# A change to a kernel

A Trainium2 kernel in Tile for eight cores. Each change is traced through the code before it is run; then its result is given, and at the end why.

## The inputs

From the reference program:

~~~python
kernel_name = 'mk_early_fusion_d1_tok_img1024_r4_4797b3'
~~~

The reference program's inputs, by name, type and shape, before any split over the cores:

~~~text
x: bfloat16 [16, 3, 96, 96]
txt: bfloat16 [16, 128, 256]
L0_tok_W_lin: bfloat16 [256, 768]
L0_tok_b_lin: bfloat16 [256]
L0_tok_class_token: bfloat16 [1, 1, 256]
L0_tok_position_embeddings: bfloat16 [1, 37, 256]
L0_attn_Wq: bfloat16 [256, 256]
L0_attn_Wk: bfloat16 [256, 64]
L0_attn_Wv: bfloat16 [256, 64]
L0_attn_Wo: bfloat16 [256, 256]
L0_ffn_w1: bfloat16 [1024, 256]
L0_ffn_conv_w: bfloat16 [1024, 1, 3]
L0_ffn_conv_b: bfloat16 [1024]
L0_ffn_w2: bfloat16 [256, 1024]
~~~

## The kernel

This version passes the check below.

~~~python
import numpy as np
import concourse.bass as bass
import concourse.tile as tile
from concourse import mybir
from concourse.kernels.custom_comms.operand import get_peer_info
from concourse.libnrt import PhysicalAddress
from concourse.replica_groups import logical_to_physical_core_id
F32 = mybir.dt.float32
BF = mybir.dt.bfloat16
F16 = mybir.dt.float16
ALU = mybir.AluOpType
ACTF = mybir.ActivationFunctionType
AX = mybir.AxisListType
T, W, HD = 165, 166, 16
M16 = 1536.0
LN_EPS = 1e-5
K0, NK = (0, 52), (116, 114)
NQ = 84
NEG = -1.0e30
def input_shard_spec():
    ax = ("core_a", "core_b", "hbm")
    return {"x": (ax, None, None, None), "txt": (ax, None, None)}
def _tables():
    p = np.arange(128)
    d = p % 16
    f = 1.0 / 10000.0 ** ((2 * (d // 2)) / 16.0)
    t = np.arange(W)
    ang = (t[None, :].astype(np.float32) * f[:, None].astype(np.float32)).astype(np.float64)
    c = np.cos(ang)
    s = np.sin(ang) * np.where(d % 2 == 0, -1.0, 1.0)[:, None]
    hi = (p % 32) >= 16
    tq = 0.25 * np.where(hi[:, None], s, c)
    rope = np.stack([tq, c, s], axis=1).astype(np.float16)
    cst = np.zeros((128, 128 + 76 + 2 * NQ), np.float32)
    cst[:, 0:128] = np.eye(128)
    for b in range(2):
        for j in range(37):
            cst[j, 128 + 39 * b + j] = 1
            cst[37 if j == 0 else 38, 128 + 39 * b + j] = 1
    for i in range(2):
        k = K0[i] + np.arange(128)[:, None]
        q = NQ * i + np.arange(NQ)[None, :]
        cst[:, 204 + NQ * i : 204 + NQ * i + NQ] = np.where((np.abs(k - q) <= 32) & (k < T), 0.0, NEG)
    return rope, cst
def bc(ap, axis, n):
    a = ap.unsqueeze(axis)
    shp = list(a.shape)
    shp[axis] = n
    return a.to_broadcast(shp)
def kernel(tc, ins, outs):
    import ml_dtypes
    nc = tc.nc
    V, S, G, PE, SY = nc.vector, nc.scalar, nc.gpsimd, nc.tensor, nc.sync
    out = outs[0]
    rope_np, cst_np = _tables()
    rope_d = nc.inline_tensor(rope_np, name="c_rope")
    cst_d = nc.inline_tensor(cst_np.astype(ml_dtypes.bfloat16), name="c_cst")
    x, txt = ins["x"], ins["txt"]
    wl, bl = ins["L0_tok_W_lin"], ins["L0_tok_b_lin"]
    cls, pos = ins["L0_tok_class_token"], ins["L0_tok_position_embeddings"]
    wq, wk, wv, wo = (ins["L0_attn_W" + c] for c in "qkvo")
    w1, cw, cb, w2 = (ins["L0_ffn_" + n] for n in ("w1", "conv_w", "conv_b", "w2"))
    with (
        tc.sbuf_pool(name="cst", bufs=1) as cp,
        tc.sbuf_pool(name="wk", bufs=2) as wp,
        tc.psum_pool(name="ps", bufs=2) as pp,
    ):
        def T_(shape, dt, name):
            return cp.tile(shape, dt, name=name)
        def two(ap):
            return ap[:, :].rearrange("(n p) f -> p n f", p=128)
        txt_sb = T_([128, 2, 256], BF, "txt_sb")
        wk_sb = T_([128, 2, 64], BF, "wk_sb")
        wq_sb = T_([128, 2, 256], BF, "wq_sb")
        wv_sb = T_([128, 2, 64], BF, "wv_sb")
        wo_sb = T_([128, 2, 256], BF, "wo_sb")
        cst = T_([128, 204 + 2 * NQ], BF, "cst")
        rope = T_([128, 3, W], F16, "rope")
        x_sb = T_([64, 36 * 96], BF, "x_sb")
        wl_sb = T_([128, 2, 768], BF, "wl_sb")
        pcb = T_([39, 256], BF, "pcb")
        w1_sb = T_([128, 8, 256], BF, "w1_sb")
        w2_sb = T_([128, 2, 1024], BF, "w2_sb")
        cwb = T_([128, 1024, 3], BF, "cwb")
        cbr = T_([1, 1024], BF, "cbr")
        xsrc = x[:, :, :, :].rearrange("b c (hp py) w -> py (b c hp) w", py=16)
        xdst = x_sb[:].rearrange("p (r w) -> p r w", w=96)
        def ld_x(eng, s):
            eng.dma_start(out=xdst[16 * s : 16 * s + 16, :, 0 : 96 - 2 * s], in_=xsrc[:, :, 2 * s : 96])
        SY.dma_start(out=txt_sb[:], in_=txt[:, :, :].rearrange("b t d -> t b d"))
        S.dma_start(out=wk_sb[:], in_=two(wk))
        SY.dma_start(out=wq_sb[:], in_=two(wq))
        S.dma_start(out=cst[:], in_=cst_d[:, :])
        SY.dma_start(out=wl_sb[:], in_=two(wl))
        S.dma_start(out=rope[:], in_=rope_d[:, :, :])
        ld_x(SY, 0)
        ld_x(SY, 1)
        ld_x(SY, 2)
        ld_x(SY, 3)
        SY.dma_start(out=wv_sb[:], in_=two(wv))
        SY.dma_start(out=pcb[0:37, :], in_=pos[0, :, :])
        SY.dma_start(out=pcb[37:38, :], in_=cls[0, :, :])
        SY.dma_start(out=pcb[38:39, :], in_=bl[:].unsqueeze(0))
        SY.dma_start(out=w1_sb[:], in_=w1[:, :].rearrange("(n p) d -> p n d", p=128))
        SY.dma_start(out=w2_sb[:], in_=two(w2))
        SY.dma_start(out=cwb[:], in_=cw[:, :, :].rearrange("h o t -> (o h) t").partition_broadcast(128))
        SY.dma_start(out=wo_sb[:], in_=two(wo))
        SY.dma_start(out=cbr[:], in_=cb[:].unsqueeze(0))
        ident = cst[:, 0:128]
        sel = cst[0:39, 128:204]
        recv = T_([128, 3, 8, 256], BF, "recv")
        neghalf = T_([128, 2], F32, "neghalf")
        G.memset(neghalf[:], -0.5)
        pT = T_([128, 3, 2, 76], BF, "pT")
        V.memset(pT[:], 0.0)
        onesf = T_([128, 128], F32, "onesf")
        V.memset(onesf[:], 1.0)
        ones1 = T_([1, 128], BF, "ones1")
        V.memset(ones1[:], 1.0)
        m16 = T_([128, 1], F32, "m16")
        V.memset(m16[:], -M16)
        v_sb = T_([128, 4, 4, 17], BF, "v_sb")
        V.memset(v_sb[:], 1.0)
        xT = T_([128, 2, 2, W], BF, "xT")
        V.memset(xT[:, :, :, 165:166], 0.0)
        qe = T_([128, 4, 2 * W + 4], BF, "qe")
        V.memset(qe[:], 0.0)
        ks = T_([128, 2, W], BF, "ks")
        V.memset(ks[:], 0.0)
        x2A = [T_([128, 2, 130], BF, f"x2A{j}") for j in range(2)]
        x2C = T_([128, 2, 78], BF, "x2C")
        ctxA = [T_([128, 2, 128], BF, f"ctxA{j}") for j in range(2)]
        ctxC = T_([128, 2, 76], BF, "ctxC")
        P = [T_([128, 16 * NQ + 44], BF, f"P{j}") for j in range(4)]
        for t_ in P:
            V.memset(t_[:, 16 * NQ :], 0.0)
        for t_ in (*x2A, x2C, ctxC):
            V.memset(t_[:], 0.0)
        V.memset(recv[:].rearrange("p a b c -> p (a b c)").bitcast(F32), 0.0)
        def stats(src, n, mv, j):
            st = wp.tile([128, 6], F32, name="st", tag="st", bufs=3)
            V.bn_stats(out=st[:n], in_=src)
            V.bn_aggr(out=mv[:n, j], in_=st[:n])
        def rstd_of(mv, n, w):
            ve = wp.tile([128, 2], F32, name="ve", tag="ve", bufs=3)
            V.tensor_scalar_add(ve[:n, :w], mv[:n, 0:w, 1], LN_EPS)
            rs = wp.tile([128, 2], F32, name="rs", tag="rs", bufs=3)
            G.tensor_tensor(out=rs[:n, :w], in0=ve[:n, :w], in1=neghalf[:n, :w], op=ALU.pow)
            return rs
        def to_T(xn, n, nm):
            ps = pp.tile([128, 2, 128], BF, name="tp" + nm, tag="t")
            for c in range(2):
                PE.transpose(ps[:, c, 0:n], xn[:n, 128 * c : 128 * c + 128], ident[:n, :n])
            return ps
        mvt = T_([128, 2, 2], F32, "mvt")
        for b in range(2):
            stats(txt_sb[:, b], 128, mvt, b)
        rst = rstd_of(mvt, 128, 2)
        for b in range(2):
            xn = wp.tile([128, 256], BF, name="xn", tag="xn")
            V.tensor_scalar(xn[:], txt_sb[:, b], mvt[:, b, 0:1], rst[:, b : b + 1], ALU.subtract, ALU.mult)
            ps = to_T(xn, 128, "a")
            S.copy(out=xT[:, :, b, 37:165], in_=ps[:])
        wqe = T_([128, 2, 4, 4, 2, 16], BF, "wqe")
        wke = T_([128, 2, 2, 4, 2, 16], BF, "wke")
        for c in range(2):
            k_ = wk_sb[:, c].rearrange("p (g d) -> p g d", g=4)
            for s in range(2):
                V.tensor_copy(out=wke[:, c, 0, :, s], in_=k_)
                for par in range(2):
                    V.tensor_copy(out=wke[:, c, 1, :, s, par::2], in_=k_[:, :, 1 - par :: 2])
        for c in range(2):
            o = wqe[:, c].rearrange("p r g s d -> p g r s d")
            i_ = wq_sb[:, c].rearrange("p (g r d) -> p g r d", g=4, r=4)
            G.tensor_copy(out=o[:, :, :, 0], in_=i_)
            for par in range(2):
                G.tensor_copy(out=o[:, :, :, 1, par::2], in_=i_[:, :, :, 1 - par :: 2])
        def qkv(t0, n):
            xin = [xT[:, c, :, t0 : t0 + n] for c in range(2)]
            kps = pp.tile([128, 2, 2, n], F32, name="kps", tag="o")
            for m in range(2):
                for c in range(2):
                    PE.matmul(kps[:, m], lhsT=wke[:, c, m], rhs=xin[c], start=(c == 0), stop=(c == 1))
            kt = wp.tile([128, 2, 2, n], F32, name=f"kt{t0}")
            V.tensor_mul(kt[:], kps[:], bc(rope[:, 1:3, t0 : t0 + n], 2, 2))
            V.tensor_add(ks[:, :, t0 : t0 + n], kt[:, 0], kt[:, 1])
            nr = 512 // (2 * n) if n > 64 else 4
            for r0 in range(0, 4, nr):
                qps = pp.tile([128, nr, 2, n], F32, name="qps", tag="o")
                for r in range(nr):
                    for c in range(2):
                        PE.matmul(qps[:, r], lhsT=wqe[:, c, r0 + r], rhs=xin[c], start=(c == 0), stop=(c == 1))
                qo = qe[:, r0 : r0 + nr, 0 : 2 * W].rearrange("p r (b t) -> p r b t", b=2)[:, :, :, t0 : t0 + n]
                V.tensor_mul(qo, qps[:], bc(bc(rope[:, 0, t0 : t0 + n], 1, 2), 1, nr))
        def vproj(i):
            nk = NK[i]
            vps = pp.tile([128, 2, 64], F32, name="vps", tag="o")
            for b in range(2):
                for c in range(2):
                    PE.matmul(vps[:nk, b], lhsT=xT[:, c, b, K0[i] : K0[i] + nk], rhs=wv_sb[:, c], start=(c == 0), stop=(c == 1))
            S.copy(out=v_sb[:nk, i::2, :, 0:16], in_=vps[:nk].rearrange("p b (g d) -> p b g d", g=4))
        qkv(37, 128)
        vproj(1)
        xv = x_sb[:].rearrange("k (b c t p) -> k b c t p", b=2, c=3, p=16)
        pv = pT[:].rearrange("k c p (b t) -> k b c t p", b=2) if False else None
        for hf in range(2):
            for b in range(2):
                o = pT[64 * hf : 64 * hf + 64, :, :, 39 * b + 1 : 39 * b + 37].rearrange("k c p t -> k c t p")
                i_ = xv[:, b, :, :, 8 * hf : 8 * hf + 2]
                (S.copy if hf else V.tensor_copy)(out=o, in_=i_)
        wlT = T_([128, 3, 2, 256], BF, "wlT")
        wlp = T_([128, 2, 3, 2, 8, 16], BF, "wlp")
        for dt in range(2):
            src = wl_sb[:, dt].rearrange("d (c y s p) -> d c p s y", c=3, y=16, s=8)
            for c in range(3):
                (V.tensor_copy if dt else S.copy)(out=wlp[:, dt, c], in_=src[:, c])
        for c in range(3):
            ps = pp.tile([128, 2, 256], BF, name="wlps", tag="t")
            for px in range(2):
                for dt in range(2):
                    PE.transpose(ps[:, px, 128 * dt : 128 * dt + 128], wlp[:, dt, c, px].rearrange("d s y -> d (s y)"), ident)
            S.copy(out=wlT[:, c], in_=ps[:])
        tok = pp.tile([76, 256], F32, name="tok", tag="o")
        for j in range(6):
            PE.matmul(tok[:], lhsT=pT[:, j // 2, j % 2], rhs=wlT[:, j // 2, j % 2], start=(j == 0), stop=False)
        PE.matmul(tok[:], lhsT=sel, rhs=pcb[:], start=False, stop=True)
        himg = T_([76, 256], F32, "himg")
        mvc = T_([128, 1, 2], F32, "mvc")
        S.copy(out=himg[:], in_=tok[:])
        stats(tok[:], 76, mvc, 0)
        rsc = rstd_of(mvc, 76, 1)
        xn = wp.tile([128, 256], BF, name="xn", tag="xn")
        V.tensor_scalar(xn[:76], tok[:], mvc[:76, 0, 0:1], rsc[:76, 0:1], ALU.subtract, ALU.mult)
        ps = to_T(xn, 76, "c")
        for b in range(2):
            S.copy(out=xT[:, :, b, 0:37], in_=ps[:, :, 39 * b : 39 * b + 37])
        rcall = T_([128, 4, 16], F32, "rcall")
        V.memset(rcall[:], 1.0)
        def attn(b, i):
            blk = 2 * b + i
            nk = NK[i]
            nq = NQ - 2 * i
            qc = W * b + NQ * i
            Pb = P[blk]
            for gp in range(2):
                sp = pp.tile([128, 2, 512], F32, name="sp", tag="s")
                for gg in range(2):
                    PE.matmul(
                        sp[:nk, gg, 0 : 4 * NQ].rearrange("p (r q) -> p r q", r=4),
                        lhsT=cst[:nk, 0:nk], rhs=bc(cst[:nk, 204 + NQ * i : 204 + NQ * i + NQ], 1, 4),
                        start=True, stop=False,
                    )
                for gg in range(2):
                    g = 2 * gp + gg
                    PE.matmul(
                        sp[:nk, gg, 0 : 4 * NQ].rearrange("p (r q) -> p r q", r=4),
                        lhsT=ks[32 * g : 32 * g + 32, b, K0[i] : K0[i] + nk],
                        rhs=qe[32 * g : 32 * g + 32, :, qc : qc + NQ],
                        start=False, stop=True,
                    )
                S.activation(
                    out=Pb[:nk, 8 * NQ * gp : 8 * NQ * gp + 8 * NQ].rearrange("p (g x) -> p g x", g=2),
                    in_=sp[:nk, :, 0 : 4 * NQ], func=ACTF.Exp,
                )
            po = pp.tile([128, 16, 17], F32, name="po", tag="o")
            for h in range(16):
                PE.matmul(po[:, h], lhsT=Pb[:nk, NQ * h : NQ * h + 128], rhs=v_sb[:nk, blk, h // 4], start=True, stop=True)
            V.reciprocal(rcall[:nq, blk], po[:nq, :, 16])
            cx = wp.tile([NQ, 16, 16], BF, name="cx", tag="cx")
            V.tensor_mul(cx[:nq], po[:nq, :, 0:16], bc(rcall[:nq, blk], 2, 16))
            ps = pp.tile([128, 2, NQ], BF, name="cps", tag="t")
            for c in range(2):
                PE.transpose(ps[:, c, :nq], cx[:nq, 8 * c : 8 * c + 8].rearrange("p h d -> p (h d)"), ident[:nq, :nq])
            if i == 0:
                S.copy(out=ctxA[b][:, :, 0:47], in_=ps[:, :, 37:84])
                S.copy(out=ctxC[:, :, 39 * b : 39 * b + 37], in_=ps[:, :, 0:37])
            else:
                S.copy(out=ctxA[b][:, :, 47:128], in_=ps[:, :, 0:81])
        attn(0, 1)
        qkv(0, 37)
        vproj(0)
        attn(1, 1)
        attn(0, 0)
        attn(1, 0)
        ident16 = T_([128, 128], F16, "ident16")
        G.tensor_copy(out=ident16[:], in_=ident)
        cwp = T_([128, 3, 1024], BF, "cwp")
        for tp in range(3):
            G.tensor_copy(out=cwp[:, tp], in_=cwb[:, :, tp])
        sums = T_([128, 2, 4], F32, "sums")
        junk = T_([128, 512], BF, "junk")
        for j, wsb in enumerate((w1_sb, w2_sb)):
            wf = wsb[:].rearrange("p n d -> p (n d)")
            for k in range(4):
                S.activation(out=junk[:], in_=wf[:, 512 * k : 512 * k + 512], func=ACTF.Abs, accum_out=sums[:, j, k : k + 1])
        mps = pp.tile([128, 8], F32, name="mps", tag="t")
        PE.matmul(mps[:], lhsT=onesf[:], rhs=sums[:].rearrange("p a b -> p (a b)"), start=True, stop=True)
        mw = T_([128, 2], F32, "mw")
        V.tensor_reduce(mw[:], mps[:].rearrange("p (a b) -> p a b", a=2), AX.X, ALU.add)
        V.tensor_scalar(mw[:], mw[:], 1.0 / 262144.0, 1e-5, ALU.mult, ALU.max)
        imw = T_([128, 2], F32, "imw")
        V.reciprocal(imw[:], mw[:])
        mwq = T_([128, 2], F32, "mwq")
        V.tensor_scalar_mul(mwq[:], mw[:], 1.0 / 127.0)
        w1T = T_([128, 2, 3, 1024], BF, "w1T")
        w2T = T_([128, 8, 256], BF, "w2T")
        tern1 = T_([128, 8, 256], F16, "tern1")
        tern2 = T_([128, 2, 1024], F16, "tern2")
        for j, (wsb, tern) in enumerate(((w1_sb, tern1), (w2_sb, tern2))):
            wf = wsb[:].rearrange("p n d -> p (n d)")
            tf = tern[:].rearrange("p n d -> p (n d)")
            V.tensor_scalar(tf, wf, imw[:, j : j + 1], M16, ALU.mult, ALU.add)
            V.tensor_scalar(tf, tf, M16 - 1.0, M16 + 1.0, ALU.max, ALU.min)
        w1t = T_([128, 2, 1024], BF, "w1t")
        for c in range(2):
            ps = pp.tile([128, 1024], F16, name="w1ps", tag="t")
            for n in range(8):
                PE.transpose(ps[:, 128 * n : 128 * n + 128], tern1[:, n, 128 * c : 128 * c + 128], ident16[:])
            S.activation(out=w1t[:, c], in_=ps[:], func=ACTF.Identity, bias=m16[:])
            for tp in range(3):
                (G if tp == 2 and c == 0 else V).tensor_mul(w1T[:, c, tp], w1t[:, c], cwp[:, tp])
        for hh in range(2):
            ps = pp.tile([128, 4, 256], F16, name="w2ps", tag="t")
            for n4 in range(4):
                n = 4 * hh + n4
                for c in range(2):
                    PE.transpose(ps[:, n4, 128 * c : 128 * c + 128], tern2[:, c, 128 * n : 128 * n + 128], ident16[:])
            S.activation(out=w2T[:, 4 * hh : 4 * hh + 4], in_=ps[:], func=ACTF.Identity, bias=m16[:])
        h1 = {}
        sizes = (128, 128, 76)
        for i in range(3):
            n = sizes[i]
            ps = pp.tile([128, 256], F32, name="wops", tag="o")
            if i < 2:
                PE.matmul(ps[:n], lhsT=ident, rhs=txt_sb[:, i], start=True, stop=False)
            for c in range(2):
                l = ctxA[i][:, c] if i < 2 else ctxC[:, c]
                PE.matmul(ps[:n], lhsT=l, rhs=wo_sb[:, c], start=(c == 0 and i == 2), stop=(c == 1))
            h = T_([128, 256], F32, f"h1_{i}")
            if i < 2:
                S.copy(out=h[:], in_=ps[:])
                hs_ = ps
            else:
                V.tensor_add(h[:n], ps[:n], himg[:])
                hs_ = h
            h1[i] = h
            mv = wp.tile([128, 1, 2], F32, name="mv", tag="mv", bufs=3)
            stats(hs_[:n], n, mv, 0)
            rs = rstd_of(mv, n, 1)
            hc = wp.tile([128, 256], F32, name="hc", tag="hc", bufs=3)
            V.tensor_scalar(hc[:n], hs_[:n], mv[:n, 0, 0:1], None, ALU.subtract)
            am = wp.tile([128, 1], F32, name="am", tag="am", bufs=3)
            V.tensor_reduce(am[:n], hc[:n], AX.X, ALU.max, apply_absolute_value=True)
            a = wp.tile([128, 1], F32, name="a", tag="a", bufs=3)
            V.tensor_scalar(a[:n], am[:n], rs[:n, 0:1], 1e-5, ALU.mult, ALU.max)
            iv = wp.tile([128, 1], F32, name="iv", tag="iv", bufs=3)
            V.reciprocal(iv[:n], a[:n])
            V.tensor_scalar(iv[:n], iv[:n], rs[:n, 0:1], 127.0, ALU.mult, ALU.mult)
            dq = wp.tile([128, 1], F32, name="dq", tag="dq", bufs=3)
            V.tensor_mul(dq[:n], a[:n], mwq[:n, 0:1])
            qf = wp.tile([128, 256], F16, name="qf", tag="qf")
            V.tensor_scalar(qf[:n], hc[:n], iv[:n], M16, ALU.mult, ALU.add)
            xq = wp.tile([128, 256], BF, name="xq", tag="xq")
            V.tensor_scalar(xq[:n], qf[:n], M16, dq[:n], ALU.subtract, ALU.mult)
            ps = to_T(xq, n, "b")
            if i < 2:
                S.copy(out=x2A[i][:, :, 1:129], in_=ps[:])
                V.tensor_copy(out=x2C[:, :, 39 * i + 38 : 39 * i + 39], in_=ps[:, :, 0:1])
            else:
                for b in range(2):
                    V.tensor_copy(out=x2A[b][:, :, 0:1], in_=ps[:, :, 39 * b + 36 : 39 * b + 37])
                    S.copy(out=x2C[:, :, 39 * b + 1 : 39 * b + 38], in_=ps[:, :, 39 * b : 39 * b + 37])
        res = [T_([128, 256], BF, f"res{i}") for i in range(3)]
        ov = out[:, :, :].rearrange("(r b) t d -> b t r d", b=2)
        def ffn(i):
            n = sizes[i]
            hp = pp.tile([128, 1024], F32, name="hp", tag="s")
            am = wp.tile([128, 2], F32, name="am2", tag="am2", bufs=3)
            sl = wp.tile([128, 1024], F32, name="sl", tag="sl")
            for hf in range(2):
                o = hp[:n, 512 * hf : 512 * hf + 512]
                hs = slice(512 * hf, 512 * hf + 512)
                PE.matmul(o, lhsT=ones1[:, :n], rhs=cbr[:, hs], start=True, stop=False)
                for tp in range(3):
                    for c in range(2):
                        l = (x2A[i] if i < 2 else x2C)[:, c, tp : tp + n]
                        PE.matmul(o, lhsT=l, rhs=w1T[:, c, tp, hs], start=False, stop=(tp == 2 and c == 1))
                S.activation(out=sl[:n, hs], in_=o, func=ACTF.Silu)
                V.tensor_reduce(am[:n, hf : hf + 1], sl[:n, hs], AX.X, ALU.max, apply_absolute_value=True)
            a = wp.tile([128, 1], F32, name="a2", tag="a2", bufs=3)
            V.tensor_scalar(a[:n], am[:n, 0:1], am[:n, 1:2], 1e-5, ALU.max, ALU.max)
            iv = wp.tile([128, 1], F32, name="iv2", tag="iv2", bufs=3)
            V.reciprocal(iv[:n], a[:n])
            V.tensor_scalar_mul(iv[:n], iv[:n], 127.0)
            dq = wp.tile([128, 1], F32, name="dq2", tag="dq2", bufs=3)
            V.tensor_mul(dq[:n], a[:n], mwq[:n, 1:2])
            q2 = wp.tile([128, 1024], F16, name="q2", tag="q2")
            q2T = wp.tile([128, 8, 128], BF, name="q2T", tag="q2T")
            fo = pp.tile([128, 256], F32, name="fo", tag="o")
            for hf in range(2):
                hs = slice(512 * hf, 512 * hf + 512)
                V.tensor_scalar(q2[:n, hs], sl[:n, hs], iv[:n], M16, ALU.mult, ALU.add)
                ps = pp.tile([128, 4, 128], F16, name="q2ps", tag="t")
                for k in range(4):
                    PE.transpose(ps[:, k, :n], q2[:n, 512 * hf + 128 * k : 512 * hf + 128 * k + 128], ident16[:n, :n])
                if hf == 0:
                    S.activation(out=q2T[:, 0:4, :n], in_=ps[:, :, :n], func=ACTF.Identity, bias=m16[:])
                else:
                    V.tensor_scalar_sub(q2T[:, 4:8, :n], ps[:, :, :n], M16)
            for k in range(8):
                PE.matmul(fo[:n], lhsT=q2T[:, k, :n], rhs=w2T[:, k], start=(k == 0), stop=(k == 7))
            V.scalar_tensor_tensor(res[i][:n], fo[:n], dq[:n], h1[i][:n], ALU.mult, ALU.add)
        with tc.collective(replica_groups=[list(range(8))], shared_outs=[recv[:]], sems=3) as cc:
            for i in range(3):
                n = sizes[i]
                ffn(i)
                for arm in tc.SwitchCoreId([mybir.EngineType.Pool]):
                    rank = arm.logical % 8
                    base = arm.logical - rank
                    def phys(r):
                        return PhysicalAddress.from_phys(
                            logical_to_physical_core_id(base + r, arm.node_id_4), node_id=arm.node_id_4
                        )
                    if rank == 0:
                        if i == 0:
                            cc.wait_entry_barrier(synchronizes=[recv[:]])
                        inc = sum(bin(get_peer_info(phys(r), phys(0)).peer_dma_mask).count("1") for r in range(1, 8))
                        cc.wait_inc(cc.sems[i], inc, acquire=[recv[:, i]])
                    else:
                        peer = get_peer_info(arm.pa, phys(0))
                        cc.remote_dma(
                            recv[:n, i, rank], res[i][:n],
                            remote_sem=cc.sems[i], pid=peer.peer_pid, routing_id=peer.peer_routing_id,
                            dma_engine_mask=peer.peer_dma_mask,
                        )
                if i < 2:
                    S.dma_start(out=ov[i, 37:165, 0], in_=res[i][:])
                    SY.dma_start(out=ov[i, 37:165, 1:8], in_=recv[:, i, 1:8])
                else:
                    for b in range(2):
                        S.dma_start(out=ov[b, 0:37, 0], in_=res[2][39 * b : 39 * b + 37])
                        SY.dma_start(out=ov[b, 0:37, 1:8], in_=recv[39 * b : 39 * b + 37, 2, 1:8])
~~~

## The check

Each version is built for the chip and then run in the instruction-level simulator with its race detector on. The run must end, and the outputs must be finite and agree with the reference within bounds. A version can fail by a data race, a semaphore race, a deadlock, NaN or inf, wrong values, a read of memory that it has not written, or a refusal by the build. The simulator fills memory that was never written with NaN and refuses most reads of bytes that still belong to an earlier tile. Tile gives a tile its slot at its first write; tiles of one tag take their slots in the order in which the code first writes them, while other ready work may be reordered; a deadlock over slots is found when the kernel is built.

## Change 1, to the kernel above

~~~diff
--- before.py
+++ after.py
@@ -93,50 +93,57 @@
         S.dma_start(out=cst[:], in_=cst_d[:, :])
         SY.dma_start(out=wl_sb[:], in_=two(wl))
         S.dma_start(out=rope[:], in_=rope_d[:, :, :])
-        ld_x(SY, 0)
-        ld_x(SY, 1)
-        ld_x(SY, 2)
-        ld_x(SY, 3)
+        for s_ in range(4):
+            ld_x(SY, s_)
         SY.dma_start(out=wv_sb[:], in_=two(wv))
         SY.dma_start(out=pcb[0:37, :], in_=pos[0, :, :])
         SY.dma_start(out=pcb[37:38, :], in_=cls[0, :, :])
         SY.dma_start(out=pcb[38:39, :], in_=bl[:].unsqueeze(0))
         SY.dma_start(out=w1_sb[:], in_=w1[:, :].rearrange("(n p) d -> p n d", p=128))
-        SY.dma_start(out=w2_sb[:], in_=two(w2))
         SY.dma_start(out=cwb[:], in_=cw[:, :, :].rearrange("h o t -> (o h) t").partition_broadcast(128))
         SY.dma_start(out=wo_sb[:], in_=two(wo))
         SY.dma_start(out=cbr[:], in_=cb[:].unsqueeze(0))
+        SY.dma_start(out=w2_sb[:], in_=two(w2))
         ident = cst[:, 0:128]
         sel = cst[0:39, 128:204]
         recv = T_([128, 3, 8, 256], BF, "recv")
         neghalf = T_([128, 2], F32, "neghalf")
-        G.memset(neghalf[:], -0.5)
         pT = T_([128, 3, 2, 76], BF, "pT")
-        V.memset(pT[:], 0.0)
-        onesf = T_([128, 128], F32, "onesf")
-        V.memset(onesf[:], 1.0)
-        ones1 = T_([1, 128], BF, "ones1")
-        V.memset(ones1[:], 1.0)
+        onesb = T_([128, 128], BF, "onesb")
+        zb = T_([128, 512], BF, "zb")
         m16 = T_([128, 1], F32, "m16")
-        V.memset(m16[:], -M16)
         v_sb = T_([128, 4, 4, 17], BF, "v_sb")
-        V.memset(v_sb[:], 1.0)
         xT = T_([128, 2, 2, W], BF, "xT")
-        V.memset(xT[:, :, :, 165:166], 0.0)
         qe = T_([128, 4, 2 * W + 4], BF, "qe")
-        V.memset(qe[:], 0.0)
         ks = T_([128, 2, W], BF, "ks")
-        V.memset(ks[:], 0.0)
         x2A = [T_([128, 2, 130], BF, f"x2A{j}") for j in range(2)]
         x2C = T_([128, 2, 78], BF, "x2C")
         ctxA = [T_([128, 2, 128], BF, f"ctxA{j}") for j in range(2)]
         ctxC = T_([128, 2, 76], BF, "ctxC")
         P = [T_([128, 16 * NQ + 44], BF, f"P{j}") for j in range(4)]
-        for t_ in P:
-            V.memset(t_[:, 16 * NQ :], 0.0)
-        for t_ in (*x2A, x2C, ctxC):
-            V.memset(t_[:], 0.0)
-        V.memset(recv[:].rearrange("p a b c -> p (a b c)").bitcast(F32), 0.0)
+        rcall = T_([128, 4, 16], F32, "rcall")
+        ident16 = T_([128, 128], F16, "ident16")
+        wqe = T_([128, 2, 4, 4, 2, 16], BF, "wqe")
+        wke = T_([128, 2, 2, 4, 2, 16], BF, "wke")
+        wlT = T_([128, 3, 2, 256], BF, "wlT")
+        wlp = T_([128, 2, 3, 2, 8, 16], BF, "wlp")
+        himg = T_([76, 256], F32, "himg")
+        mvt = T_([128, 2, 2], F32, "mvt")
+        mvc = T_([128, 1, 2], F32, "mvc")
+        cwp = T_([128, 3, 1024], BF, "cwp")
+        wabs = T_([128, 2, 2048], BF, "wabs")
+        sums = T_([128, 2], F32, "sums")
+        junk = T_([128, 512], BF, "junk")
+        mw = T_([128, 2], F32, "mw")
+        imw = T_([128, 2], F32, "imw")
+        mwq = T_([128, 2], F32, "mwq")
+        w1T = T_([128, 2, 3, 1024], BF, "w1T")
+        w2T = T_([128, 8, 256], BF, "w2T")
+        tern1 = T_([128, 8, 256], F16, "tern1")
+        tern2 = T_([128, 2, 1024], F16, "tern2")
+        w1t = T_([128, 2, 1024], BF, "w1t")
+        sizes = (128, 128, 76)
+        h1 = [T_([128, 256], F32, f"h1_{i}") for i in range(3)]
         def stats(src, n, mv, j):
             st = wp.tile([128, 6], F32, name="st", tag="st", bufs=3)
             V.bn_stats(out=st[:n], in_=src)
@@ -152,46 +159,35 @@
             for c in range(2):
                 PE.transpose(ps[:, c, 0:n], xn[:n, 128 * c : 128 * c + 128], ident[:n, :n])
             return ps
-        mvt = T_([128, 2, 2], F32, "mvt")
-        for b in range(2):
-            stats(txt_sb[:, b], 128, mvt, b)
-        rst = rstd_of(mvt, 128, 2)
-        for b in range(2):
+        def ln_apply(src, n, mean, rstd, nm):
             xn = wp.tile([128, 256], BF, name="xn", tag="xn")
-            V.tensor_scalar(xn[:], txt_sb[:, b], mvt[:, b, 0:1], rst[:, b : b + 1], ALU.subtract, ALU.mult)
-            ps = to_T(xn, 128, "a")
-            S.copy(out=xT[:, :, b, 37:165], in_=ps[:])
-        wqe = T_([128, 2, 4, 4, 2, 16], BF, "wqe")
-        wke = T_([128, 2, 2, 4, 2, 16], BF, "wke")
-        for c in range(2):
-            k_ = wk_sb[:, c].rearrange("p (g d) -> p g d", g=4)
-            for s in range(2):
-                V.tensor_copy(out=wke[:, c, 0, :, s], in_=k_)
-                for par in range(2):
-                    V.tensor_copy(out=wke[:, c, 1, :, s, par::2], in_=k_[:, :, 1 - par :: 2])
-        for c in range(2):
-            o = wqe[:, c].rearrange("p r g s d -> p g r s d")
-            i_ = wq_sb[:, c].rearrange("p (g r d) -> p g r d", g=4, r=4)
-            G.tensor_copy(out=o[:, :, :, 0], in_=i_)
-            for par in range(2):
-                G.tensor_copy(out=o[:, :, :, 1, par::2], in_=i_[:, :, :, 1 - par :: 2])
-        def qkv(t0, n):
-            xin = [xT[:, c, :, t0 : t0 + n] for c in range(2)]
+            V.tensor_scalar(xn[:n], src, mean, rstd, ALU.subtract, ALU.mult)
+            return to_T(xn, n, nm)
+        def warm(k, w=512):
+            for _ in range(k):
+                ps = pp.tile([128, 512], F32, name="wps", tag="t")
+                PE.matmul(ps[:, :w], lhsT=onesb[:], rhs=zb[:, :w], start=True, stop=True)
+        xin = {}
+        def k_mm(t0, n):
+            xin[t0] = [xT[:, c, :, t0 : t0 + n] for c in range(2)]
             kps = pp.tile([128, 2, 2, n], F32, name="kps", tag="o")
             for m in range(2):
                 for c in range(2):
-                    PE.matmul(kps[:, m], lhsT=wke[:, c, m], rhs=xin[c], start=(c == 0), stop=(c == 1))
+                    PE.matmul(kps[:, m], lhsT=wke[:, c, m], rhs=xin[t0][c], start=(c == 0), stop=(c == 1))
+            return kps
+        def k_rope(kps, t0, n):
             kt = wp.tile([128, 2, 2, n], F32, name=f"kt{t0}")
             V.tensor_mul(kt[:], kps[:], bc(rope[:, 1:3, t0 : t0 + n], 2, 2))
             V.tensor_add(ks[:, :, t0 : t0 + n], kt[:, 0], kt[:, 1])
-            nr = 512 // (2 * n) if n > 64 else 4
-            for r0 in range(0, 4, nr):
-                qps = pp.tile([128, nr, 2, n], F32, name="qps", tag="o")
-                for r in range(nr):
-                    for c in range(2):
-                        PE.matmul(qps[:, r], lhsT=wqe[:, c, r0 + r], rhs=xin[c], start=(c == 0), stop=(c == 1))
-                qo = qe[:, r0 : r0 + nr, 0 : 2 * W].rearrange("p r (b t) -> p r b t", b=2)[:, :, :, t0 : t0 + n]
-                V.tensor_mul(qo, qps[:], bc(bc(rope[:, 0, t0 : t0 + n], 1, 2), 1, nr))
+        def q_mm(t0, n, r0, nr):
+            qps = pp.tile([128, nr, 2, n], F32, name="qps", tag="o")
+            for r in range(nr):
+                for c in range(2):
+                    PE.matmul(qps[:, r], lhsT=wqe[:, c, r0 + r], rhs=xin[t0][c], start=(c == 0), stop=(c == 1))
+            return qps
+        def q_rope(qps, t0, n, r0, nr):
+            qo = qe[:, r0 : r0 + nr, 0 : 2 * W].rearrange("p r (b t) -> p r b t", b=2)[:, :, :, t0 : t0 + n]
+            V.tensor_mul(qo, qps[:], bc(bc(rope[:, 0, t0 : t0 + n], 1, 2), 1, nr))
         def vproj(i):
             nk = NK[i]
             vps = pp.tile([128, 2, 64], F32, name="vps", tag="o")
@@ -199,75 +195,55 @@
                 for c in range(2):
                     PE.matmul(vps[:nk, b], lhsT=xT[:, c, b, K0[i] : K0[i] + nk], rhs=wv_sb[:, c], start=(c == 0), stop=(c == 1))
             S.copy(out=v_sb[:nk, i::2, :, 0:16], in_=vps[:nk].rearrange("p b (g d) -> p b g d", g=4))
-        qkv(37, 128)
-        vproj(1)
         xv = x_sb[:].rearrange("k (b c t p) -> k b c t p", b=2, c=3, p=16)
-        pv = pT[:].rearrange("k c p (b t) -> k b c t p", b=2) if False else None
-        for hf in range(2):
-            for b in range(2):
-                o = pT[64 * hf : 64 * hf + 64, :, :, 39 * b + 1 : 39 * b + 37].rearrange("k c p t -> k c t p")
-                i_ = xv[:, b, :, :, 8 * hf : 8 * hf + 2]
-                (S.copy if hf else V.tensor_copy)(out=o, in_=i_)
-        wlT = T_([128, 3, 2, 256], BF, "wlT")
-        wlp = T_([128, 2, 3, 2, 8, 16], BF, "wlp")
-        for dt in range(2):
+        def patch(hf, b):
+            o = pT[64 * hf : 64 * hf + 64, :, :, 39 * b + 1 : 39 * b + 37].rearrange("k c p t -> k c t p")
+            (S.copy if hf else V.tensor_copy)(out=o, in_=xv[:, b, :, :, 8 * hf : 8 * hf + 2])
+        def wl_perm(dt, c):
             src = wl_sb[:, dt].rearrange("d (c y s p) -> d c p s y", c=3, y=16, s=8)
-            for c in range(3):
-                (V.tensor_copy if dt else S.copy)(out=wlp[:, dt, c], in_=src[:, c])
-        for c in range(3):
+            (V.tensor_copy if dt else S.copy)(out=wlp[:, dt, c], in_=src[:, c])
+        def wl_trans(c):
             ps = pp.tile([128, 2, 256], BF, name="wlps", tag="t")
             for px in range(2):
                 for dt in range(2):
                     PE.transpose(ps[:, px, 128 * dt : 128 * dt + 128], wlp[:, dt, c, px].rearrange("d s y -> d (s y)"), ident)
             S.copy(out=wlT[:, c], in_=ps[:])
-        tok = pp.tile([76, 256], F32, name="tok", tag="o")
-        for j in range(6):
-            PE.matmul(tok[:], lhsT=pT[:, j // 2, j % 2], rhs=wlT[:, j // 2, j % 2], start=(j == 0), stop=False)
-        PE.matmul(tok[:], lhsT=sel, rhs=pcb[:], start=False, stop=True)
-        himg = T_([76, 256], F32, "himg")
-        mvc = T_([128, 1, 2], F32, "mvc")
-        S.copy(out=himg[:], in_=tok[:])
-        stats(tok[:], 76, mvc, 0)
-        rsc = rstd_of(mvc, 76, 1)
-        xn = wp.tile([128, 256], BF, name="xn", tag="xn")
-        V.tensor_scalar(xn[:76], tok[:], mvc[:76, 0, 0:1], rsc[:76, 0:1], ALU.subtract, ALU.mult)
-        ps = to_T(xn, 76, "c")
-        for b in range(2):
-            S.copy(out=xT[:, :, b, 0:37], in_=ps[:, :, 39 * b : 39 * b + 37])
-        rcall = T_([128, 4, 16], F32, "rcall")
-        V.memset(rcall[:], 1.0)
-        def attn(b, i):
-            blk = 2 * b + i
+        def scores(b, i, gp):
             nk = NK[i]
-            nq = NQ - 2 * i
             qc = W * b + NQ * i
-            Pb = P[blk]
-            for gp in range(2):
-                sp = pp.tile([128, 2, 512], F32, name="sp", tag="s")
-                for gg in range(2):
-                    PE.matmul(
-                        sp[:nk, gg, 0 : 4 * NQ].rearrange("p (r q) -> p r q", r=4),
-                        lhsT=cst[:nk, 0:nk], rhs=bc(cst[:nk, 204 + NQ * i : 204 + NQ * i + NQ], 1, 4),
-                        start=True, stop=False,
-                    )
-                for gg in range(2):
-                    g = 2 * gp + gg
-                    PE.matmul(
-                        sp[:nk, gg, 0 : 4 * NQ].rearrange("p (r q) -> p r q", r=4),
-                        lhsT=ks[32 * g : 32 * g + 32, b, K0[i] : K0[i] + nk],
-                        rhs=qe[32 * g : 32 * g + 32, :, qc : qc + NQ],
-                        start=False, stop=True,
-                    )
-                S.activation(
-                    out=Pb[:nk, 8 * NQ * gp : 8 * NQ * gp + 8 * NQ].rearrange("p (g x) -> p g x", g=2),
-                    in_=sp[:nk, :, 0 : 4 * NQ], func=ACTF.Exp,
+            sp = pp.tile([128, 2, 512], F32, name="sp", tag="s")
+            for gg in range(2):
+                PE.matmul(
+                    sp[:nk, gg, 0 : 4 * NQ].rearrange("p (r q) -> p r q", r=4),
+                    lhsT=cst[:nk, 0:nk], rhs=bc(cst[:nk, 204 + NQ * i : 204 + NQ * i + NQ], 1, 4),
+                    start=True, stop=False,
                 )
+            for gg in range(2):
+                g = 2 * gp + gg
+                PE.matmul(
+                    sp[:nk, gg, 0 : 4 * NQ].rearrange("p (r q) -> p r q", r=4),
+                    lhsT=ks[32 * g : 32 * g + 32, b, K0[i] : K0[i] + nk],
+                    rhs=qe[32 * g : 32 * g + 32, :, qc : qc + NQ],
+                    start=False, stop=True,
+                )
+            S.activation(
+                out=P[2 * b + i][:nk, 8 * NQ * gp : 8 * NQ * gp + 8 * NQ].rearrange("p (g x) -> p g x", g=2),
+                in_=sp[:nk, :, 0 : 4 * NQ], func=ACTF.Exp,
+            )
+        def pv_mm(b, i):
+            blk, nk = 2 * b + i, NK[i]
             po = pp.tile([128, 16, 17], F32, name="po", tag="o")
             for h in range(16):
-                PE.matmul(po[:, h], lhsT=Pb[:nk, NQ * h : NQ * h + 128], rhs=v_sb[:nk, blk, h // 4], start=True, stop=True)
+                PE.matmul(po[:, h], lhsT=P[blk][:nk, NQ * h : NQ * h + 128], rhs=v_sb[:nk, blk, h // 4], start=True, stop=True)
+            return po
+        def pv_norm(po, b, i):
+            blk, nq = 2 * b + i, NQ - 2 * i
             V.reciprocal(rcall[:nq, blk], po[:nq, :, 16])
             cx = wp.tile([NQ, 16, 16], BF, name="cx", tag="cx")
             V.tensor_mul(cx[:nq], po[:nq, :, 0:16], bc(rcall[:nq, blk], 2, 16))
+            return cx
+        def pv_out(cx, b, i):
+            nq = NQ - 2 * i
             ps = pp.tile([128, 2, NQ], BF, name="cps", tag="t")
             for c in range(2):
                 PE.transpose(ps[:, c, :nq], cx[:nq, 8 * c : 8 * c + 8].rearrange("p h d -> p (h d)"), ident[:nq, :nq])
@@ -276,59 +252,38 @@
                 S.copy(out=ctxC[:, :, 39 * b : 39 * b + 37], in_=ps[:, :, 0:37])
             else:
                 S.copy(out=ctxA[b][:, :, 47:128], in_=ps[:, :, 0:81])
-        attn(0, 1)
-        qkv(0, 37)
-        vproj(0)
-        attn(1, 1)
-        attn(0, 0)
-        attn(1, 0)
-        ident16 = T_([128, 128], F16, "ident16")
-        G.tensor_copy(out=ident16[:], in_=ident)
-        cwp = T_([128, 3, 1024], BF, "cwp")
-        for tp in range(3):
-            G.tensor_copy(out=cwp[:, tp], in_=cwb[:, :, tp])
-        sums = T_([128, 2, 4], F32, "sums")
-        junk = T_([128, 512], BF, "junk")
-        for j, wsb in enumerate((w1_sb, w2_sb)):
-            wf = wsb[:].rearrange("p n d -> p (n d)")
+        wsrc = [t_[:].rearrange("p n d -> p (n d)") for t_ in (w1_sb, w2_sb)]
+        wtern = [t_[:].rearrange("p n d -> p (n d)") for t_ in (tern1, tern2)]
+        U16 = mybir.dt.uint16
+        def w_sum(j):
+            V.tensor_single_scalar(wabs[:, j].bitcast(U16), wsrc[j].bitcast(U16), 32767, op=ALU.bitwise_and)
+            ps = pp.tile([128, 512], F32, name="wsum", tag="t")
             for k in range(4):
-                S.activation(out=junk[:], in_=wf[:, 512 * k : 512 * k + 512], func=ACTF.Abs, accum_out=sums[:, j, k : k + 1])
-        mps = pp.tile([128, 8], F32, name="mps", tag="t")
-        PE.matmul(mps[:], lhsT=onesf[:], rhs=sums[:].rearrange("p a b -> p (a b)"), start=True, stop=True)
-        mw = T_([128, 2], F32, "mw")
-        V.tensor_reduce(mw[:], mps[:].rearrange("p (a b) -> p a b", a=2), AX.X, ALU.add)
-        V.tensor_scalar(mw[:], mw[:], 1.0 / 262144.0, 1e-5, ALU.mult, ALU.max)
-        imw = T_([128, 2], F32, "imw")
-        V.reciprocal(imw[:], mw[:])
-        mwq = T_([128, 2], F32, "mwq")
-        V.tensor_scalar_mul(mwq[:], mw[:], 1.0 / 127.0)
-        w1T = T_([128, 2, 3, 1024], BF, "w1T")
-        w2T = T_([128, 8, 256], BF, "w2T")
-        tern1 = T_([128, 8, 256], F16, "tern1")
-        tern2 = T_([128, 2, 1024], F16, "tern2")
-        for j, (wsb, tern) in enumerate(((w1_sb, tern1), (w2_sb, tern2))):
-            wf = wsb[:].rearrange("p n d -> p (n d)")
-            tf = tern[:].rearrange("p n d -> p (n d)")
-            V.tensor_scalar(tf, wf, imw[:, j : j + 1], M16, ALU.mult, ALU.add)
-            V.tensor_scalar(tf, tf, M16 - 1.0, M16 + 1.0, ALU.max, ALU.min)
-        w1t = T_([128, 2, 1024], BF, "w1t")
-        for c in range(2):
+                PE.matmul(ps[:], lhsT=onesb[:], rhs=wabs[:, j, 512 * k : 512 * k + 512], start=(k == 0), stop=(k == 3))
+            S.activation(out=junk[:], in_=ps[:], func=ACTF.Copy, accum_out=sums[:, j : j + 1])
+        def w_mean(j):
+            js = slice(j, j + 1)
+            V.tensor_scalar(mw[:, js], sums[:, js], 1.0 / 262144.0, 1e-5, ALU.mult, ALU.max)
+            V.reciprocal(imw[:, js], mw[:, js])
+            V.tensor_scalar_mul(mwq[:, js], mw[:, js], 1.0 / 127.0)
+        def w_tern(j, e):
+            e.tensor_scalar(wtern[j], wsrc[j], imw[:, j : j + 1], M16, ALU.mult, ALU.add)
+            e.tensor_scalar(wtern[j], wtern[j], M16 - 1.0, M16 + 1.0, ALU.max, ALU.min)
+        def w1_trans(c):
             ps = pp.tile([128, 1024], F16, name="w1ps", tag="t")
             for n in range(8):
                 PE.transpose(ps[:, 128 * n : 128 * n + 128], tern1[:, n, 128 * c : 128 * c + 128], ident16[:])
-            S.activation(out=w1t[:, c], in_=ps[:], func=ACTF.Identity, bias=m16[:])
-            for tp in range(3):
-                (G if tp == 2 and c == 0 else V).tensor_mul(w1T[:, c, tp], w1t[:, c], cwp[:, tp])
-        for hh in range(2):
+            V.tensor_scalar_sub(w1t[:, c], ps[:], M16)
+        def w1_mul(e, tp, c):
+            e.tensor_mul(w1T[:, c, tp], w1t[:, c], cwp[:, tp])
+        def w2_trans(hh):
             ps = pp.tile([128, 4, 256], F16, name="w2ps", tag="t")
             for n4 in range(4):
                 n = 4 * hh + n4
                 for c in range(2):
                     PE.transpose(ps[:, n4, 128 * c : 128 * c + 128], tern2[:, c, 128 * n : 128 * n + 128], ident16[:])
             S.activation(out=w2T[:, 4 * hh : 4 * hh + 4], in_=ps[:], func=ACTF.Identity, bias=m16[:])
-        h1 = {}
-        sizes = (128, 128, 76)
-        for i in range(3):
+        def wo_mm(i):
             n = sizes[i]
             ps = pp.tile([128, 256], F32, name="wops", tag="o")
             if i < 2:
@@ -336,40 +291,172 @@
             for c in range(2):
                 l = ctxA[i][:, c] if i < 2 else ctxC[:, c]
                 PE.matmul(ps[:n], lhsT=l, rhs=wo_sb[:, c], start=(c == 0 and i == 2), stop=(c == 1))
-            h = T_([128, 256], F32, f"h1_{i}")
+            return ps
+        def ln2(i, ps):
+            n = sizes[i]
+            h = h1[i]
+            if i < 2:
+                src = ps
+            else:
+                V.tensor_add(h[:n], ps[:n], himg[:])
+                src = h
+            mv = wp.tile([128, 1, 2], F32, name="mv", tag="mv", bufs=3)
+            stats(src[:n], n, mv, 0)
+            rs = rstd_of(mv, n, 1)
+            hc = wp.tile([128, 256], F32, name="hc", tag="hc", bufs=3)
+            S.activation(out=hc[:n], in_=src[:n], func=ACTF.Identity, scale=-1.0, bias=mv[:n, 0, 0:1])
             if i < 2:
                 S.copy(out=h[:], in_=ps[:])
-                hs_ = ps
-            else:
-                V.tensor_add(h[:n], ps[:n], himg[:])
-                hs_ = h
-            h1[i] = h
-            mv = wp.tile([128, 1, 2], F32, name="mv", tag="mv", bufs=3)
-            stats(hs_[:n], n, mv, 0)
-            rs = rstd_of(mv, n, 1)
-            hc = wp.tile([128, 256], F32, name="hc", tag="hc", bufs=3)
-            V.tensor_scalar(hc[:n], hs_[:n], mv[:n, 0, 0:1], None, ALU.subtract)
+            return hc, rs
+        def quant(i, hc, rs):
+            n = sizes[i]
             am = wp.tile([128, 1], F32, name="am", tag="am", bufs=3)
             V.tensor_reduce(am[:n], hc[:n], AX.X, ALU.max, apply_absolute_value=True)
             a = wp.tile([128, 1], F32, name="a", tag="a", bufs=3)
             V.tensor_scalar(a[:n], am[:n], rs[:n, 0:1], 1e-5, ALU.mult, ALU.max)
             iv = wp.tile([128, 1], F32, name="iv", tag="iv", bufs=3)
             V.reciprocal(iv[:n], a[:n])
-            V.tensor_scalar(iv[:n], iv[:n], rs[:n, 0:1], 127.0, ALU.mult, ALU.mult)
+            V.tensor_scalar(iv[:n], iv[:n], rs[:n, 0:1], -127.0, ALU.mult, ALU.mult)
             dq = wp.tile([128, 1], F32, name="dq", tag="dq", bufs=3)
             V.tensor_mul(dq[:n], a[:n], mwq[:n, 0:1])
             qf = wp.tile([128, 256], F16, name="qf", tag="qf")
             V.tensor_scalar(qf[:n], hc[:n], iv[:n], M16, ALU.mult, ALU.add)
             xq = wp.tile([128, 256], BF, name="xq", tag="xq")
             V.tensor_scalar(xq[:n], qf[:n], M16, dq[:n], ALU.subtract, ALU.mult)
-            ps = to_T(xq, n, "b")
+            return xq
+        def x2_out(i, xq):
+            ps = to_T(xq, sizes[i], "b")
             if i < 2:
                 S.copy(out=x2A[i][:, :, 1:129], in_=ps[:])
                 V.tensor_copy(out=x2C[:, :, 39 * i + 38 : 39 * i + 39], in_=ps[:, :, 0:1])
             else:
                 for b in range(2):
                     V.tensor_copy(out=x2A[b][:, :, 0:1], in_=ps[:, :, 39 * b + 36 : 39 * b + 37])
-                    S.copy(out=x2C[:, :, 39 * b + 1 : 39 * b + 38], in_=ps[:, :, 39 * b : 39 * b + 37])
+                S.copy(
+                    out=x2C[:].rearrange("p c (b t) -> p c b t", b=2)[:, :, :, 1:38],
+                    in_=ps[:, :, 0:78].rearrange("p c (b t) -> p c b t", b=2)[:, :, :, 0:37],
+                )
+        E_ = mybir.EngineType
+        with tc.manual_schedule(engines={E_.PE, E_.Activation, E_.DVE, E_.Pool}):
+            V.memset(onesb[:], 1.0)
+            V.memset(zb[:], 0.0)
+            V.memset(pT[:], 0.0)
+            V.memset(m16[:], -M16)
+            V.memset(xT[:, :, :, 165:166], 0.0)
+            V.memset(qe[:, :, 165:166], 0.0)
+            V.memset(qe[:, :, 331:336], 0.0)
+            V.memset(ks[:, :, 165:166], 0.0)
+            V.memset(v_sb[:], 1.0)
+            V.memset(rcall[:], 1.0)
+            for t_ in P:
+                V.memset(t_[:, 16 * NQ :], 0.0)
+            G.memset(neghalf[:], -0.5)
+            for t_ in (*x2A, x2C, ctxC):
+                G.memset(t_[:], 0.0)
+            warm(7)
+            stats(txt_sb[:, 0], 128, mvt, 0)
+            stats(txt_sb[:, 1], 128, mvt, 1)
+            for c in range(2):
+                o = wqe[:, c].rearrange("p r g s d -> p g r s d")
+                i_ = wq_sb[:, c].rearrange("p (g r d) -> p g r d", g=4, r=4)
+                G.tensor_copy(out=o[:, :, :, 0], in_=i_)
+                for par in range(2):
+                    G.tensor_copy(out=o[:, :, :, 1, par::2], in_=i_[:, :, :, 1 - par :: 2])
+                if c == 0:
+                    rst = rstd_of(mvt, 128, 2)
+            for c in range(2):
+                k_ = wk_sb[:, c].rearrange("p (g d) -> p g d", g=4)
+                for s in range(2):
+                    V.tensor_copy(out=wke[:, c, 0, :, s], in_=k_)
+                    for par in range(2):
+                        V.tensor_copy(out=wke[:, c, 1, :, s, par::2], in_=k_[:, :, 1 - par :: 2])
+            for b in range(2):
+                ps = ln_apply(txt_sb[:, b], 128, mvt[:, b, 0:1], rst[:, b : b + 1], "a")
+                S.copy(out=xT[:, :, b, 37:165], in_=ps[:])
+            for c in range(3):
+                wl_perm(0, c)
+                wl_perm(1, c)
+            G.tensor_copy(out=ident16[:], in_=ident)
+            G.memset(recv[:].rearrange("p a b c -> p (a b c)").bitcast(F32), 0.0)
+            kps = k_mm(37, 128)
+            k_rope(kps, 37, 128)
+            wl_trans(0)
+            qps = q_mm(37, 128, 0, 2)
+            patch(0, 0)
+            patch(0, 1)
+            q_rope(qps, 37, 128, 0, 2)
+            wl_trans(1)
+            patch(1, 0)
+            patch(1, 1)
+            qps = q_mm(37, 128, 2, 2)
+            q_rope(qps, 37, 128, 2, 2)
+            wl_trans(2)
+            scores(0, 1, 0)
+            tok = pp.tile([76, 256], F32, name="tok", tag="o")
+            for j in range(6):
+                PE.matmul(tok[:], lhsT=pT[:, j // 2, j % 2], rhs=wlT[:, j // 2, j % 2], start=(j == 0), stop=False)
+            PE.matmul(tok[:], lhsT=sel, rhs=pcb[:], start=False, stop=True)
+            stats(tok[:], 76, mvc, 0)
+            rsc = rstd_of(mvc, 76, 1)
+            for tp in range(3):
+                G.tensor_copy(out=cwp[:, tp], in_=cwb[:, :, tp])
+            scores(0, 1, 1)
+            vproj(1)
+            S.copy(out=himg[:], in_=tok[:])
+            w_sum(0)
+            scores(1, 1, 0)
+            xc_ps = ln_apply(tok[:], 76, mvc[:76, 0, 0:1], rsc[:76, 0:1], "c")
+            for b in range(2):
+                S.copy(out=xT[:, :, b, 0:37], in_=xc_ps[:, :, 39 * b : 39 * b + 37])
+            po = pv_mm(0, 1)
+            scores(1, 1, 1)
+            cx = pv_norm(po, 0, 1)
+            kps = k_mm(0, 37)
+            k_rope(kps, 0, 37)
+            qps = q_mm(0, 37, 0, 4)
+            q_rope(qps, 0, 37, 0, 4)
+            scores(0, 0, 0)
+            pv_out(cx, 0, 1)
+            vproj(0)
+            scores(0, 0, 1)
+            po = pv_mm(1, 1)
+            cx = pv_norm(po, 1, 1)
+            w_mean(0)
+            w_tern(0, V)
+            scores(1, 0, 0)
+            pv_out(cx, 1, 1)
+            w1_trans(0)
+            scores(1, 0, 1)
+            po = pv_mm(0, 0)
+            cx = pv_norm(po, 0, 0)
+            pv_out(cx, 0, 0)
+            w1_trans(1)
+            w1_mul(G, 0, 0)
+            w1_mul(V, 1, 0)
+            po = pv_mm(1, 0)
+            cx = pv_norm(po, 1, 0)
+            pv_out(cx, 1, 0)
+            wa = wo_mm(0)
+            ha, ra = ln2(0, wa)
+            wc = wo_mm(2)
+            hc_, rc_ = ln2(2, wc)
+            w1_mul(V, 1, 1)
+            w1_mul(G, 0, 1)
+            xqa = quant(0, ha, ra)
+            x2_out(0, xqa)
+            wb = wo_mm(1)
+            hb, rb = ln2(1, wb)
+            xqc = quant(2, hc_, rc_)
+            x2_out(2, xqc)
+            w1_mul(V, 2, 0)
+            w1_mul(V, 2, 1)
+            xqb = quant(1, hb, rb)
+            x2_out(1, xqb)
+            w_sum(1)
+            w_mean(1)
+            w_tern(1, G)
+            w2_trans(0)
+            w2_trans(1)
         res = [T_([128, 256], BF, f"res{i}") for i in range(3)]
         ov = out[:, :, :].rearrange("(r b) t d -> b t r d", b=2)
         def ffn(i):
@@ -380,11 +467,12 @@
             for hf in range(2):
                 o = hp[:n, 512 * hf : 512 * hf + 512]
                 hs = slice(512 * hf, 512 * hf + 512)
-                PE.matmul(o, lhsT=ones1[:, :n], rhs=cbr[:, hs], start=True, stop=False)
-                for tp in range(3):
+                PE.matmul(o, lhsT=onesb[0:1, :n], rhs=cbr[:, hs], start=True, stop=False)
+                taps = (1, 2, 0) if i < 2 else (0, 1, 2)
+                for tp in taps:
                     for c in range(2):
                         l = (x2A[i] if i < 2 else x2C)[:, c, tp : tp + n]
-                        PE.matmul(o, lhsT=l, rhs=w1T[:, c, tp, hs], start=False, stop=(tp == 2 and c == 1))
+                        PE.matmul(o, lhsT=l, rhs=w1T[:, c, tp, hs], start=False, stop=(tp == taps[2] and c == 1))
                 S.activation(out=sl[:n, hs], in_=o, func=ACTF.Silu)
                 V.tensor_reduce(am[:n, hf : hf + 1], sl[:n, hs], AX.X, ALU.max, apply_absolute_value=True)
             a = wp.tile([128, 1], F32, name="a2", tag="a2", bufs=3)
~~~

### Trace

**Step 1. Hunks.**
- Load queue: `ld_x` becomes a loop, and the `w2_sb` load moves to the end of the SY queue.
- Setup: early memsets go. Tiles such as `wqe`, `wlT`, `rcall`, `h1` are declared earlier; `onesb`, `zb` and `wabs` are new; `sums` shrinks to [128,2].
- `qkv` splits into `k_mm`, `k_rope`, `q_mm`, `q_rope`; `warm` is new on tag "t".
- `attn` splits into `scores`, `pv_mm`, `pv_norm`, `pv_out`.
- Weight means go through `w_sum` with a bitwise AND and matmuls; `w_tern(1, G)` runs on Pool.
- `ln2` uses a negated centring and `quant` uses -127.0; the `x2C` copies merge.
- A `tc.manual_schedule` block fixes the order on PE, Activation, DVE and Pool; the memsets inside it change ranges for `qe` and `ks`.
- `ffn`: the bias uses `onesb[0:1]`, and the taps are reordered.

**Step 2. Loads.** The loop issues the same four `ld_x` calls. `w2_sb` is first read in `w_sum(1)`, near the end, and that read carries a tile dependency on its load. Nothing changes there.

**Step 3. PSUM space.** Tag "t" peaks at 2 KiB (`wps`, `wsum`, `w1ps`), so 2 slots take 2 banks. Tag "o" peaks at `qps` 2·2·128·4 = 2048 bytes, so 2 banks. Tag "s" is 4 KiB, so 4 banks. The sum is 8 of 8, which the PSUM page of the Trainium skill gives as the count.

**Step 4. Can slots of "o" deadlock under the fixed order?** First writes run: kps, qps, qps, tok, vps, po(0,1), kps(0), qps(0), vps(0), po(1,1), po(0,0), po(1,0), wo(0), wo(2), wo(1).
- po(0,1) takes the slot of vps, whose one reader, the `v_sb` copy in `vproj(1)`, is written before it. Tok's readers (`stats`, the `himg` copy, `ln_apply`) are all written before `po = pv_mm(0, 1)`.
- qps(0) takes po(0,1)'s slot, and `cx = pv_norm(po, 0, 1)` precedes it.
- wo(1) takes the slot of wo(0) or of wo(2), and `ln2(0, wa)` and `ln2(2, wc)` have finished with them in program order.

Each release precedes the next claim in the one written order, so no cycle forms.

**Step 5. Tag "t" and the SBUF tags.** Each "t" tile is consumed inside its helper or, for `xc_ps`, right after. The `wps` tiles have no reader. `hc` holds ha, hc_, hb in 3 bufs. `rs` is allocated as rst, rsc, ra, rc_, rb: rc_ reuses rst and rb reuses rsc, both already spent. `xq` gets its third tile after `x2_out(0, xqa)`. `cx(0,1)` is consumed by `pv_out(cx, 0, 1)` before the name is rebound. No slot is stuck.

**Step 6. Weight sums.** 32767 clears the sign bit of bf16 seen as uint16; the Trainium skill's page on DVE scalar operands says such logic passes raw bits. With `onesb` all ones, four matmuls accumulate column sums into one bank, and the `Copy` activation sums 512 columns into `sums[:, j]`. That is the total over 262144 elements, replicated on every partition, and `w_mean` scales by the same constant. The value agrees with the old path up to rounding.

**Step 7. Signs in `ln2`.** `scale=-1.0, bias=mv[:n, 0, 0:1]` gives mean − src. The absolute maximum is unchanged, and `-127.0` restores the sign in `qf`. Correct.

**Step 8. Coverage of `w1T`.** The (tp, c) calls are (0,0), (1,0), (1,1), (0,1), (2,0), (2,1): all six. In `ffn`, taps (1,2,0) stop at tap 0 with c == 1, the last matmul. The group still opens with the bias matmul.

**Step 9. Merged `x2C` copy.** `ps[:, :, 0:78]` names columns 76 and 77, which `to_T` with n = 76 never wrote. After `[:, :, :, 0:37]` the columns touched are 0..36 and 39..75. The destinations are 1..37 and 40..76, as before. Nothing unwritten is read.

**Step 10. Who writes `ks`?** The memset covers column 165. `k_rope` at t0 = 37 writes 37..164. `scores(0,1)` reads 52..165, all written. `scores(0,0)` reads 0..115 after `k_rope(kps, 0, 37)`. Closed.

**Step 11. Who writes `qe`?** The old code had `V.memset(qe[:], 0.0)` over all 336 columns. The new code has:

`V.memset(qe[:, :, 165:166], 0.0)` and `V.memset(qe[:, :, 331:336], 0.0)`.

The view in `q_rope` is b-major with W = 166. The calls at t0 = 37 write 37..164 for b = 0 and 203..330 for b = 1. The call at t0 = 0 writes 0..36 and 166..202. By the end every column has a writer; the question is whether each has one before its first read.

The first score call is `scores(0, 1, 0)`: b = 0, i = 1, so `qc = W * b + NQ * i` = 84, and `rhs=qe[32 * g : 32 * g + 32, :, qc : qc + NQ]` reads columns 84..167.
- 84..164: written by `q_rope(qps, 37, 128, 0, 2)` and `(…, 2, 2)`, covering r = 0..3.
- 165: memset.
- 166 and 167: these are b = 1, tokens 0 and 1. Their only writer is `q_rope(qps, 0, 37, 0, 4)`.

That writer comes after `scores(0, 1, 0)`, `scores(0, 1, 1)` and even `pv_mm(0, 1)`. It cannot move ahead: its input `xT[:, :, b, 0:37]` is copied after `scores(1, 1, 0)`, and the manual block fixes PE order. So the matmul reads two columns per r on 32 partitions that nothing has written, in a bufs=1 tile whose slot was first written by the narrow memset.

**Step 12. Does it matter that those queries are discarded?** The scores for q = 82 and 83 become NaN in the simulator, since the mask add does not cure NaN. `Exp` would carry it into `P[1]`, and `pv_mm` into po rows 82 and above. `pv_norm` reads only `:nq` = 82 rows, so the outputs themselves would stay finite. The access is still a read of never-written bytes, and non-finite values would arise on the way. The check names both, and the read comes first.

**Step 13. Remaining scores.** `scores(1,1)` reads 250..333, covered by 203..330 and the memset. `scores(0,0)` and `scores(1,0)` follow the t0 = 0 write. Only batch 0, block 1 overruns into batch 1.

**Step 14. Other removed memsets.** The `P` pads, `rcall`, `v_sb`, `pT`, `x2A`, `x2C`, `ctxC` and `recv` keep full memsets before their reads. `xT` column 165 is set before `vproj(1)` reads 52..165.

**Step 15. Weighing.** Slots, arithmetic and coverage hold elsewhere. The one certain fault is `qe` columns 166 and 167, read by `scores(0, 1, 0)` with no earlier writer on any schedule the block allows. The forecast is a failure as a read of never-written memory; the same event seen as NaN on the way is the near alternative.

Verdict before the run: it reads memory that it has not written, or goes out of bounds (chance of passing: 6 in 100).

### Result

The version read memory that it had not written, or went out of bounds.

~~~text
concourse.bass_interp.WorkerFailure: Worker process crashed during simulation: 1 (exit code 1), 2 (exit code 1), 3 (exit code 1), 4 (exit code 1), 5 (exit code 1), 6 (exit code 1), 7 (exit code 1), 8 (exit code 1)
Worker 1 raised RuntimeError: Attempt to read data for sbuf tensor qe_144 (id: 28) accessed memory that's partially uninitialized
(The other workers' errors are in this exception's `raised`, and on stderr.)
~~~

## Trying a fix

Step 11 found this fault. The message's qe_144 is the tile qe, and its partly uninitialized bytes are columns 166 and 167 of the span 84..167 that scores(0, 1, 0) reads. The first memset has to cover 165..167 before that read; the later q_rope still replaces both columns.

~~~diff
--- before.py
+++ after.py
@@ -344,5 +344,5 @@
             V.memset(m16[:], -M16)
             V.memset(xT[:, :, :, 165:166], 0.0)
-            V.memset(qe[:, :, 165:166], 0.0)
+            V.memset(qe[:, :, 165:168], 0.0)
             V.memset(qe[:, :, 331:336], 0.0)
             V.memset(ks[:, :, 165:166], 0.0)
~~~

The wider memset gives every column of 84..167 a writer before the first score matmul. Zeros give finite scores for the two discarded queries. The write of 166..202 now overlaps the memset and must follow the reads in scores(0, 1, 1), an order its place in the block already gives. No tile or slot is added. What remains is a second fault that the early crash hid. Chance of passing: 88 in 100.

The patched version passed the check.

The run confirms that a writer for 166 and 167 ahead of `scores(0, 1, 0)` ends the refusal, and that no second fault was hidden; the patched version was not run on a chip. The patch cures the fault, since the bytes now hold zeros when read. It gives up only the narrowness of one memset, by two columns per `r`. Restoring `V.memset(qe[:], 0.0)` inside the block would also give them a writer.

## Why change 1 failed

The deciding rule is the check's own, here for a score matmul's `rhs`: no read of bytes never written, even where no output depends on them. The passing kernel also ran `attn(0, 1)` before `qkv(0, 37)`; `V.memset(qe[:], 0.0)` protected it. The stray queries 82 and 83 reach only `po` rows 82 and 83, while `pv_norm` reads `:nq` = 82 rows. No run on a chip is shown.

The trace in hindsight. The forecast was right, and Step 11 decided it. Step 12 is false where it says "into po rows 82 and above". The lhsT is `NQ * h : NQ * h + 128`, so rows 84 to 127 hold the next head's columns 0..43, or the zeroed pad after head 15; only rows 82 and 83 take the undefined values. Its conclusion that `:nq` = 82 keeps the outputs finite stands. Step 5 is incomplete where it names only `xc_ps` as consumed outside its helper: the two tiles that `ln_apply` returns for `"a"` are too, each by the `S.copy` on the next line, so no slot is stuck. The failing result settles that the read is refused before any NaN could be reported, and the pass of the patched version bears out that the rest of the change holds under the check.

To carry over. When a full memset is narrowed to the pad columns, and a fixed-width window over a packed layout runs past one batch's end, check that the neighbour's first columns are written before that window's first read, not merely by the end of the kernel.
